# The conditioning-matrix front end of the MoE FFN kernel: row-wise gather straight to SBUF, on-chip block-diagonal assembly, more PE warm-up, and a different Pool weight-split instruction

A Trainium2 kernel in raw Bass, reviewed for correctness before it was run.

## The reference

~~~python
import numpy as np
import jax
import jax.numpy as jnp
def _softmax(x, axis=-1):
    return jax.nn.softmax(x, axis=axis)
def _gelu(x):
    return jax.nn.gelu(x, approximate=True)
def _silu(x):
    return jax.nn.silu(x)
def _sigmoid(x):
    return jax.nn.sigmoid(x)
def _layernorm(x, axis=-1, eps=1e-05):
    m = jnp.mean(x, axis=axis, keepdims=True)
    v = jnp.var(x, axis=axis, keepdims=True)
    return (x - m) / jnp.sqrt(v + eps)
def _scatter_add(tgt, idx, src, axis=0):
    return tgt.at[idx].add(src)
def _segment_sum(src, seg, n):
    return jax.ops.segment_sum(src, seg, n)
kernel_name = 'mk_adaln_ffn_d1_seqx_r8_3508ba'
def setup_inputs(seed: int=0):
    np.random.seed(seed)
    _w = jnp.asarray
    def _rec_inputs():
        import jax
        import jax.numpy as jnp
        _rk = jax.random.key(seed)
        x = -7.109e-05 + 0.9999 * jax.random.normal(jax.random.fold_in(_rk, 1), (32, 32, 256), jnp.float32)
        _lenS = 32 - jax.random.randint(jax.random.fold_in(_rk, 7), (32,), 0, max(1, 32 // 4) + 1, jnp.int32)
        _lenS2 = 32 - jax.random.randint(jax.random.fold_in(_rk, 8), (32,), 0, max(1, 32 // 4) + 1, jnp.int32)
        itok_B_1_198 = jax.random.randint(jax.random.fold_in(_rk, 11), (32,), 1, 199, jnp.int32)
        return (x, itok_B_1_198)
    x, itok_B_1_198 = _rec_inputs()
    def _L0_cond_setup():
        import jax, jax.numpy as jnp
        import numpy as np
        B, C, T = (128, 32, 256)
        S, D = (200, 32)
        key = jax.random.key(seed)
        k1, k2, k3 = jax.random.split(key, 3)
        x = jax.random.normal(k1, (B, C, T), dtype=jnp.float32)
        conditions = jax.random.randint(k2, (B,), 0, S, dtype=jnp.int64)
        weights = jax.random.normal(k3, (S, C, D), dtype=jnp.float32) / jnp.sqrt(jnp.float32(C))
        return {'x': x, 'conditions': conditions, 'weights': weights}
    _L0_cond_all = _L0_cond_setup()
    _L0_cond_in = {k: v for k, v in _L0_cond_all.items() if k in ('weights',)}
    del _L0_cond_all
    def _L0_ffn_setup():
        import jax, jax.numpy as jnp
        import numpy as np
        TOP_K = 4
        key = jax.random.key(seed)
        ks = jax.random.split(key, 8)
        B, S, D, E, H, HS = (2, 256, 256, 16, 128, 512)
        scaled = lambda k, shape, fan: jax.random.normal(k, shape, jnp.float32) * fan ** (-0.5)
        return {'x': jax.random.normal(ks[0], (B, S, D), jnp.float32), 'w_router': scaled(ks[1], (D, E), D), 'we1': scaled(ks[2], (E, D, H), D), 'we3': scaled(ks[3], (E, D, H), D), 'we2': scaled(ks[4], (E, H, D), H), 'ws1': scaled(ks[5], (D, HS), D), 'ws3': scaled(ks[6], (D, HS), D), 'ws2': scaled(ks[7], (HS, D), HS)}
    _L0_ffn_all = _L0_ffn_setup()
    _L0_ffn_in = {k: v for k, v in _L0_ffn_all.items() if k in ('w_router', 'we1', 'we3', 'we2', 'ws1', 'ws3', 'ws2')}
    del _L0_ffn_all
    return {'x': x, 'itok_B_1_198': itok_B_1_198, 'L0_cond_weights': _L0_cond_in['weights'], 'L0_ffn_w_router': _L0_ffn_in['w_router'], 'L0_ffn_we1': _L0_ffn_in['we1'], 'L0_ffn_we3': _L0_ffn_in['we3'], 'L0_ffn_we2': _L0_ffn_in['we2'], 'L0_ffn_ws1': _L0_ffn_in['ws1'], 'L0_ffn_ws3': _L0_ffn_in['ws3'], 'L0_ffn_ws2': _L0_ffn_in['ws2']}
def reference(x, itok_B_1_198, L0_cond_weights, L0_ffn_w_router, L0_ffn_we1, L0_ffn_we3, L0_ffn_we2, L0_ffn_ws1, L0_ffn_ws3, L0_ffn_ws2):
    import jax
    import jax.numpy as jnp
    def _L0_cond_ref(x, conditions, weights):
        import jax, jax.numpy as jnp
        import numpy as np
        B, C, T = (128, 32, 256)
        S, D = (200, 32)
        w = weights[conditions]
        return jnp.einsum('bct,bcd->bdt', x, w)
    def _L0_ffn_ref(x, w_router, we1, we3, we2, ws1, ws3, ws2):
        import jax, jax.numpy as jnp
        import numpy as np
        TOP_K = 4
        B, S, D = x.shape
        T = B * S
        E = w_router.shape[1]
        xt = x.reshape(T, D)
        probs = jax.nn.softmax(xt @ w_router, axis=-1)
        top_w, top_i = jax.lax.top_k(probs, TOP_K)
        top_w = top_w / jnp.sum(top_w, axis=-1, keepdims=True)
        cw = jnp.zeros((T, E), xt.dtype).at[jnp.arange(T)[:, None], top_i].add(top_w)
        g = jax.nn.silu(jnp.einsum('td,edh->teh', xt, we1)) * jnp.einsum('td,edh->teh', xt, we3)
        g = g * cw[:, :, None]
        moe_out = jnp.einsum('teh,ehd->td', g, we2)
        shared = jax.nn.silu(xt @ ws1) * (xt @ ws3) @ ws2
        k = TOP_K
        out = shared / (k + 1) + moe_out * (k / (k + 1))
        return out.reshape(B, S, D)
    x = x + _L0_ffn_ref(_L0_cond_ref(x, itok_B_1_198, L0_cond_weights), L0_ffn_w_router, L0_ffn_we1, L0_ffn_we3, L0_ffn_we2, L0_ffn_ws1, L0_ffn_ws3, L0_ffn_ws2)
    return x
_drawn_inputs = setup_inputs
def setup_inputs(seed=0):
    import zlib
    import numpy as np
    out = dict(_drawn_inputs(seed))
    spreads = {}
    factors = {}
    for name, (base, spread) in spreads.items():
        noise = np.random.default_rng([zlib.crc32(name.encode()), seed]).standard_normal(out[name].shape)
        drawn = base * np.exp(spread * noise) if base else spread * noise
        out[name] = jnp.asarray(drawn.astype(out[name].dtype))
    for name, factor in factors.items():
        out[name] = (out[name] * factor).astype(out[name].dtype)
    return out
~~~

## The kernel before

This version passed the check below.

~~~python
from contextlib import ExitStack
import numpy as np
import concourse.bass as bass
from concourse import mybir
ALU = mybir.AluOpType
ACT = mybir.ActivationFunctionType
AX = mybir.AxisListType
F32 = mybir.dt.float32
BF16 = mybir.dt.bfloat16
F32R = mybir.dt.float32r
I32 = mybir.dt.int32
U32 = mybir.dt.uint32
P = 128
TOP_K = 4
def adaln_ffn(nc, x, itok, cond_w, w_router, we1, we3, we2, ws1, ws3, ws2, out):
    B, C, D = x.shape
    E, _, H = we1.shape
    HS = ws1.shape[1]
    T = B * C
    KD = D // P
    TT = T // P
    Q = P // C
    HALF = T // 2
    TH = HALF // P
    NSH = HS // H
    UNITS = NSH + E
    WC = 2 * KD * H + D
    RAW = 4
    LEAD = 2
    WARM = 4
    POOL_E = 2
    NT = T * TOP_K // P + E
    PAIRS = NT // 2
    XW = D + 1
    NOWHERE = T * TOP_K
    RING = 4
    LAG = 3
    ZR = 2 * RING
    assert NSH == RAW and E % RAW == 0 and NT % ZR == 0 and H == P and D == 2 * H and HALF == 512 and TH == 4
    with ExitStack() as ctx:
        def sb(name, shape, dt=F32):
            return ctx.enter_context(nc.sbuf_tensor(name, shape, dt))
        def sem(name):
            return ctx.enter_context(nc.semaphore(name))
        cond_of = nc.dram_tensor("cond_of", [B, C * C], F32).ap()
        sent = nc.dram_tensor("sent", [NT * P, XW], F32).ap()
        result = nc.dram_tensor("result", [T * TOP_K, D], F32).ap()
        acc = sb("acc", [P, TT, D])
        itok_b = sb("itok_b", [B, 1], I32)
        cond_bd = sb("cond_bd", [P, TT, P])
        y_hi = sb("y_hi", [P, KD, T], F32R)
        y_lo = sb("y_lo", [P, KD, T], F32R)
        rows = sb("rows", [P, 2 * TT * XW])
        y_row = rows[:, :].rearrange("p (c t w) -> p c t w", c=2, w=XW)
        where_i = sb("where_i", [P, 2, TT], I32)
        wr = sb("wr", [P, KD, E])
        wr_pair = sb("wr_pair", [P, KD, 2, E], F32R)
        lgt = sb("lgt", [2 * E, T])
        ident = sb("ident", [P, P])
        w_raw = sb("w_raw", [P, RAW, WC])
        w_hi = sb("w_hi", [P, E, WC], F32R)
        w_lo = sb("w_lo", [P, E, WC], F32R)
        back_in = w_lo[:, :, :].rearrange("p e n -> p (e n)")[:, 0:TT * TOP_K * D].bitcast(F32).rearrange("p (t k d) -> p t k d", t=TT, k=TOP_K)
        sil = sb("sil", [P, 2, HALF])
        g = sb("g", [P, 2, HALF])
        g_hi = sb("g_hi", [P, 2, HALF], F32R)
        g_lo = sb("g_lo", [P, 2, HALF], F32R)
        xt = sb("xt", [P, RING, 2, XW])
        yo = sb("yo", [P, RING, 2, D])
        cond_b = yo[0:B, 0:2, :, :].rearrange("b r i d -> b (r i d)")
        warm = yo[:, RING - 1, :, :].rearrange("p i d -> p (i d)")
        dest_i = sb("dest_i", [P, PAIRS, 2], I32)
        lg = sb("lg", [P, TT, E])
        lmax = sb("lmax", [P, TT])
        prob = sb("prob", [P, TT, E])
        psumv = sb("psumv", [P, TT])
        prec = sb("prec", [P, TT])
        top_v = sb("top_v", [P, TT, 8])
        top_i = sb("top_i", [P, TT, 8], U32)
        top_f = sb("top_f", [P, TT, TOP_K])
        top_w = sb("top_w", [P, TT, TOP_K])
        top_s = sb("top_s", [P, TT])
        top_r = sb("top_r", [P, TT])
        iota_i = sb("iota_i", [P, E], I32)
        iota_e = sb("iota_e", [P, E])
        pick = sb("pick", [P, TT, TOP_K, E])
        picked = sb("picked", [P, TT, TOP_K, E])
        mask = sb("mask", [P, TT, E], BF16)
        tri = sb("tri", [P, P], BF16)
        ones = sb("ones", [P, P], BF16)
        tri_e = sb("tri_e", [P, E, E])
        fill_i = sb("fill_i", [P, TT], I32)
        fill = sb("fill", [P, TT])
        over = sb("over", [P, E, TT])
        tiles_e = sb("tiles_e", [P, E])
        before_e = sb("before_e", [P, E, E])
        base_e = sb("base_e", [P, E])
        end_e = sb("end_e", [P, E])
        slot_te = sb("slot_te", [P, TT, E])
        slot_i = sb("slot_i", [P, TT, TOP_K], I32)
        tile_i = sb("tile_i", [P, NT], I32)
        tile_f = sb("tile_f", [P, NT])
        ended = sb("ended", [1, NT, E])
        tile_e = sb("tile_e", [1, NT])
        tile_e_i = sb("tile_e_i", [1, PAIRS + 2, 4], I32)
        gate_ps = [ctx.enter_context(nc.psum_tensor(f"gate_ps{h}", [P, HALF], F32)) for h in range(2)]
        up_ps = [ctx.enter_context(nc.psum_tensor(f"up_ps{h}", [P, HALF], F32)) for h in range(2)]
        down_ps = [[ctx.enter_context(nc.psum_tensor(f"down_ps{h}{j}", [P, HALF], F32)) for j in range(2)]
                   for h in range(2)]
        y_ps = [[gate_ps[h], up_ps[h]] for h in range(2)]
        lgt_ps = [down_ps[1][j][0:2 * E, :] for j in range(2)]
        lg_ps = down_ps[1][1]
        rank_ps = down_ps[1][1]
        row_ps = [down_ps[0][0], down_ps[0][1], gate_ps[1], up_ps[1]]
        xt_ps, gu_ps, out_ps = ([b[:, :].rearrange("p (i d) -> p i d", i=2) for b in banks] for banks in (gate_ps, up_ps, down_ps[1]))
        gt_ps = [b[:, 0:2 * P].rearrange("p (i d) -> p i d", i=2) for b in down_ps[0]]
        tx = [y[:, :, 0:HALF].rearrange("p b (i d) -> p b i d", i=2) for y in (y_hi, y_lo)]
        tg = [v[:, :, 0:2 * P].rearrange("p b (i d) -> p b i d", i=2) for v in (g_hi, g_lo)]
        t_sil, t_gated = (v[:, :, 0:2 * P].rearrange("p b (i d) -> p b i d", i=2) for v in (sil, g))
        x_in = [sem(f"x_in{h}") for h in range(2)]
        itok_in = sem("itok_in")
        wr_in = sem("wr_in")
        const_done = sem("const_done")
        gathered = sem("gathered")
        zeroed = sem("zeroed")
        sent_zero = sem("sent_zero")
        cond_out = sem("cond_out")
        bd_zero = sem("bd_zero")
        bd_in = sem("bd_in")
        warm_ready = sem("warm_ready")
        cond_done = sem("cond_done")
        y_hi_done = sem("y_hi_done")
        y_lo_done = sem("y_lo_done")
        wr_hi_done = sem("wr_hi_done")
        wr_lo_done = sem("wr_lo_done")
        lgt_done = sem("lgt_done")
        lgt_out = sem("lgt_out")
        lg_done = sem("lg_done")
        row_done = sem("row_done")
        row_out = sem("row_out")
        where_done = sem("where_done")
        route = sem("route")
        exp_in = sem("exp_in")
        exp_done = sem("exp_done")
        mask_done = sem("mask_done")
        rank_done = sem("rank_done")
        slot_done = sem("slot_done")
        tile_e_done = sem("tile_e_done")
        token_sent = [sem(f"token_sent{k}") for k in range(TOP_K)]
        w_in = [sem(f"w_in{k}") for k in range(RAW)]
        lead_hi = sem("lead_hi")
        lead_split = sem("lead_split")
        pool_hi = sem("pool_hi")
        pool_split = sem("pool_split")
        late_hi = sem("late_hi")
        late_split = sem("late_split")
        gate_done = sem("gate_done")
        up_done = sem("up_done")
        silu_done = sem("silu_done")
        g_done = sem("g_done")
        g_hi_done = sem("g_hi_done")
        g_lo_done = sem("g_lo_done")
        down_done = sem("down_done")
        added = sem("added")
        xt_in = [sem(f"xt_in{r}") for r in range(RING)]
        t_turned = sem("t_turned")
        t_x_hi = sem("t_x_hi")
        t_x_lo = sem("t_x_lo")
        t_dest = sem("t_dest")
        t_gate_up = sem("t_gate_up")
        t_silu = sem("t_silu")
        t_g = sem("t_g")
        t_g_turned = sem("t_g_turned")
        t_g_hi = sem("t_g_hi")
        t_g_lo = sem("t_g_lo")
        t_down = sem("t_down")
        t_out = sem("t_out")
        result_out = [sem(f"result_out{r}") for r in range(RING)]
        back = [sem(f"back{t}") for t in range(TT)]
        combined = sem("combined")
        out_done = sem("out_done")
        x_tiles = x.rearrange("(g q) c t -> (q c) g t", q=Q)
        out_tiles = out.rearrange("(g q) c t -> (q c) g t", q=Q)
        def w_slot(u):
            return E - NSH + u
        def w13(w, slot, m, k):
            at = (k * 2 + m) * H
            return w[:, slot, at:at + H]
        def w2(w, slot):
            return w[:, slot, 2 * KD * H:WC]
        def of(w, e, a, b):
            return w[:, bass.ds(e, 1), a:b].rearrange("p a n -> p (a n)")
        def late_after(s):
            first = POOL_E + 2 * (s - POOL_E)
            return range(max(first, POOL_E), E if s == 2 * NSH - 1 else first + 2)
        def spread(v, n):
            return v.rearrange("p (a b) -> p a b", b=1).to_broadcast((v.shape[0], v.shape[1], n))
        def repeat(v, n):
            return v.rearrange("p (b a) -> p b a", b=1).to_broadcast((v.shape[0], n, v.shape[1]))
        START = LAG + RING
        LOOPS = (PAIRS - START) // RING
        def rounds(eng, body):
            def at(q, r):
                def pair(d):
                    a, b = (q, r - d) if r >= d else (q - 1, r - d + RING)
                    if isinstance(q, int) and not 0 <= RING * a + b < PAIRS:
                        return None
                    return a, b
                body(pair)
            for i in range(START):
                at(i // RING, i % RING)
            with eng.Fori(0, LOOPS) as m:
                for u in range(RING):
                    at(m + (START + u) // RING, (START + u) % RING)
            for i in range(START + LOOPS * RING, PAIRS + LAG):
                at(i // RING, i % RING)
        def number(pair):
            return RING * pair[0] + pair[1]
        def reused(pair):
            return not isinstance(pair[0], int) or pair[0] > 0
        block = ctx.enter_context(nc.Block())
        @block.sync
        def _(sp):
            sp.dma_start(itok_b[:, :], itok.rearrange("(b a) -> b a", a=1)).then_inc(itok_in, 16)
            for h in range(2):
                sp.dma_start(acc[:, TH * h:TH * h + TH, :], x_tiles[:, TH * h:TH * h + TH, :]).then_inc(x_in[h], 16)
            def load(k, s1, s3, s2):
                for m, s in enumerate((s1, s3)):
                    dst = w_raw[:, k, 0:2 * KD * H].rearrange("p (k m h) -> p k m h", k=KD, m=2)[:, :, m, :]
                    sp.dma_start(dst, s).then_inc(w_in[k], 16)
                sp.dma_start(w2(w_raw, k), s2).then_inc(w_in[k], 16)
            def load_expert(k, e):
                s1, s3 = (w.rearrange("e (k p) h -> e p k h", p=P)[bass.ds(e, 1)]
                          .rearrange("e p k h -> (e p) k h") for w in (we1, we3))
                load(k, s1, s3, we2[bass.ds(e, 1)].rearrange("e h d -> (e h) d"))
            for k in range(NSH):
                s1, s3 = (w.rearrange("(k p) (s h) -> s p k h", p=P, h=H)[k] for w in (ws1, ws3))
                load(k, s1, s3, ws2[k * H:(k + 1) * H, :])
            for k in range(LEAD):
                sp.wait_ge(lead_split, k + 1)
                load_expert(k, k)
            sp.wait_ge(zeroed, 2)
            sp.wait_ge(bd_in, 16 * Q)
            zero_rows = sent.rearrange("(p r) w -> p (r w)", p=P)
            for r in range(0, NT, ZR):
                sp.dma_start(zero_rows[:, r * XW:(r + ZR) * XW], xt[:, :, :, :].rearrange("p r i w -> p (r i w)")).then_inc(sent_zero, 16)
            for k in range(LEAD, RAW):
                sp.wait_ge(pool_split, k - LEAD + 1)
                load_expert(k, k)
            with sp.Fori(1, E // RAW) as i:
                for k in range(RAW):
                    sp.wait_ge(late_split, (i - 1) * RAW + k + 1)
                    load_expert(k, i * RAW + k)
            for k in range(TOP_K):
                sp.wait_ge(token_sent[k], 16 * TT)
            def load_pair(pair):
                t = pair(0)
                if t is None:
                    return
                if reused(t):
                    sp.wait_ge(t_dest, number(t) - RING + 1)
                src = sent.rearrange("(t i p) w -> t p i w", p=P, i=2)[bass.ds(number(t), 1)].rearrange("t p i w -> (t p) i w")
                sp.dma_start(xt[:, t[1], :, :], src).then_inc(xt_in[t[1]], 16)
            rounds(sp, load_pair)
            for r in range(RING):
                sp.wait_ge(result_out[r], 32 * len(range(r, PAIRS, RING)))
            for t in range(TT):
                src = result.rearrange("(t p k) d -> t p (k d)", p=P, k=TOP_K)[t]
                sp.dma_start(back_in[:, t, :, :].rearrange("p k d -> p (k d)"), src).then_inc(back[t], 16)
        @block.gpsimd
        def _(pool):
            pool.wait_ge(itok_in, 16)
            pool.indirect_dma_start(
                cond_b, None, cond_w.rearrange("s c d -> s (c d)"),
                bass.IndirectOffsetOnAxis(ap=itok_b[:, :], axis=0),
            ).then_inc(gathered, 16)
            pool.iota(iota_i[:, :], pattern=[[1, E]], base=0, channel_multiplier=0).then_inc(const_done, 1)
            pool.iota(fill_i[:, :], pattern=[[P, TT]], base=0, channel_multiplier=0).then_inc(const_done, 1)
            pool.iota(tile_i[:, :], pattern=[[1, NT]], base=0, channel_multiplier=0).then_inc(const_done, 1)
            pool.iota(where_i[:, :, :], pattern=[[1, 2], [TOP_K * P, TT]], base=-NOWHERE, channel_multiplier=TOP_K).then_inc(const_done, 1)
            pool.memset(ident[:, :], 1.0).then_inc(const_done, 1)
            pool.memset(tri[:, :], 1.0).then_inc(const_done, 1)
            pool.memset(tri_e[:, :, :], 1.0).then_inc(const_done, 1)
            pool.memset(ones[:, :], 1.0).then_inc(const_done, 1)
            pool.wait_ge(const_done, 8)
            pool.affine_select(out=ident[:, :], in_=ident[:, :], compare_op=ALU.is_equal, fill=0.0, base=0,
                               pattern=[[-1, P]], channel_multiplier=1).then_inc(const_done, 1)
            pool.affine_select(out=tri[:, :], in_=tri[:, :], compare_op=ALU.is_gt, fill=0.0, base=0,
                               pattern=[[1, P]], channel_multiplier=-1).then_inc(const_done, 1)
            pool.affine_select(out=tri_e[:, :, :], in_=tri_e[:, :, :], compare_op=ALU.is_gt, fill=0.0, base=0,
                               pattern=[[1, E], [-1, E]], channel_multiplier=0).then_inc(const_done, 1)
            pool.tensor_copy(y_row[:, :, :, D], where_i[:, :, :]).then_inc(where_done, 1)
            for n, (k, slot) in enumerate([(2, w_slot(2)), (3, w_slot(3)), (0, 0), (1, 1)]):
                pool.wait_ge(w_in[k], 48 * (n // 2 + 1))
                pool.tensor_copy(w_hi[:, slot, :], w_raw[:, k, :]).then_inc(pool_hi, 1)
                pool.wait_ge(pool_hi, n + 1)
                pool.tensor_tensor(w_lo[:, slot, :], w_raw[:, k, :], w_hi[:, slot, :].bitcast(F32), ALU.subtract).then_inc(pool_split, 1)
            pool.wait_ge(where_done, 1)
            pool.wait_ge(row_out, 8)
            pool.wait_ge(slot_done, 1)
            pool.wait_ge(sent_zero, 16 * len(range(0, NT, ZR)))
            for k in range(TOP_K):
                if k >= 2:
                    pool.wait_ge(token_sent[k - 2], 16 * TT)
                    pool.tensor_scalar(y_row[:, k % 2, :, D], y_row[:, k % 2, :, D], 2.0, 1.0, ALU.add, ALU.mult).then_inc(where_done, 1)
                    pool.wait_ge(where_done, k)
                for t in range(TT):
                    pool.indirect_dma_start(
                        sent, bass.IndirectOffsetOnAxis(ap=slot_i[:, t, k:k + 1], axis=0),
                        y_row[:, k % 2, t, :], None,
                    ).then_inc(token_sent[k], 16)
            for n in range(PAIRS):
                r = n % RING
                pool.wait_ge(t_dest, n + 1)
                pool.wait_ge(t_out, n + 1)
                for i in range(2):
                    pool.indirect_dma_start(
                        result, bass.IndirectOffsetOnAxis(ap=dest_i[:, n, i:i + 1], axis=0),
                        yo[:, r, i, :], None, bounds_check=NOWHERE - 1, oob_is_err=False,
                    ).then_inc(result_out[r], 16)
        @block.scalar
        def _(act):
            act.dma_start(wr[:, :, :], w_router.rearrange("(k p) e -> p k e", p=P)).then_inc(wr_in, 16)
            act.wait_ge(gathered, 16)
            act.dma_start(cond_of, cond_b).then_inc(cond_out, 16)
            act.wait_ge(bd_zero, 1)
            act.wait_ge(cond_out, 16)
            for q in range(Q):
                r = slice(q * C, (q + 1) * C)
                act.dma_start(cond_bd[r, :, r], cond_of.rearrange("(t q) (c d) -> q c t d", q=Q, c=C)[q]).then_inc(bd_in, 16)
            act.wait_ge(wr_in, 16)
            act.activation(wr_pair[:, :, 0, :], wr[:, :, :], ACT.Copy).then_inc(wr_hi_done, 1)
            def lead(k):
                act.wait_ge(w_in[k], 48)
                act.activation(w_hi[:, w_slot(k), :], w_raw[:, k, :], ACT.Copy).then_inc(lead_hi, 1)
            lead(0)
            lead(1)
            for h in range(2):
                act.wait_ge(cond_done, h + 1)
                for k in range(KD):
                    act.activation(y_hi[:, k, h * HALF:(h + 1) * HALF], y_ps[h][k][:, :], ACT.Copy).then_inc(y_hi_done, 1)
            for h in range(2):
                act.wait_ge(lgt_done, h + 1)
                act.activation(lgt[:, h * HALF:(h + 1) * HALF], lgt_ps[h], ACT.Copy).then_inc(lgt_out, 1)
            def copy_rows(j):
                act.wait_ge(row_done, j + 1)
                for c in range(2):
                    act.activation(y_row[:, c, 2 * j:2 * j + 2, 0:D], row_ps[j][:, :].rearrange("p (i d) -> p i d", i=2), ACT.Copy).then_inc(row_out, 1)
            copy_rows(0)
            act.wait_ge(exp_in, 1)
            act.activation(prob[:, :, :], lg[:, :, :], ACT.Exp).then_inc(exp_done, 1)
            for j in range(1, 4):
                copy_rows(j)
            def late(e):
                act.wait_ge(w_in[e % RAW], 48 * (e // RAW + 2))
                if e == POOL_E:
                    act.wait_ge(pool_split, 2 * LEAD)
                if e >= w_slot(0):
                    act.wait_ge(down_done, 2 * (e - w_slot(0) + 1))
                ins = act.activation(w_hi[:, e, :], w_raw[:, e % RAW, :], ACT.Copy)
                ins.then_inc(late_hi, POOL_E + 1 if e == POOL_E else 1)
            for s in range(2 * NSH):
                h = s % 2
                act.wait_ge(gate_done, s + 1)
                if s >= 2:
                    act.wait_ge(g_done, s - 1)
                act.activation(sil[:, h, :], gate_ps[h][:, :], ACT.Silu).then_inc(silu_done, 1)
                act.wait_ge(g_done, s + 1)
                if s >= 2:
                    act.wait_ge(down_done, s - 1)
                act.activation(g_hi[:, h, :], g[:, h, :], ACT.Copy).then_inc(g_hi_done, 1)
                for e in late_after(s):
                    late(e)
            def pair_round(pair):
                if t := pair(0):
                    n, b = number(t), t[1] % 2
                    act.wait_ge(t_turned, n + 1)
                    act.activation(tx[0][:, b, :, :], xt_ps[b], ACT.Copy).then_inc(t_x_hi, 1)
                if t := pair(1):
                    n, b = number(t), t[1] % 2
                    act.wait_ge(t_gate_up, n + 1)
                    act.activation(t_sil[:, b, :, :], gu_ps[b][:, :, 0:H], ACT.Silu).then_inc(t_silu, 1)
                if t := pair(2):
                    n, b = number(t), t[1] % 2
                    act.wait_ge(t_g_turned, n + 1)
                    act.activation(tg[0][:, b, :, :], gt_ps[b], ACT.Copy).then_inc(t_g_hi, 1)
                if t := pair(3):
                    n = number(t)
                    if reused(t):
                        act.wait_ge(result_out[t[1]], 32 * t[0])
                    act.wait_ge(t_down, n + 1)
                    act.activation(yo[:, t[1], :, :], out_ps[t[1] % 2], ACT.Copy).then_inc(t_out, 1)
            act.wait_ge(late_split, E)
            rounds(act, pair_round)
            for t in range(TT):
                act.wait_ge(combined, t + 1)
                act.dma_start(out_tiles[:, t, :], acc[:, t, :]).then_inc(out_done, 16)
            act.wait_ge(out_done, 16 * TT)
        @block.vector
        def _(dve):
            dve.memset(warm, 0.0).then_inc(warm_ready, 1)
            dve.memset(cond_bd[:, :, :], 0.0).then_inc(bd_zero, 1)
            dve.memset(xt[:, :, :, :], 0.0).then_inc(zeroed, 1)
            dve.memset(tile_e_i[:, :, :], 0).then_inc(zeroed, 1)
            dve.wait_ge(wr_hi_done, 1)
            dve.tensor_tensor(wr_pair[:, :, 1, :], wr[:, :, :], wr_pair[:, :, 0, :].bitcast(F32), ALU.subtract).then_inc(wr_lo_done, 1)
            dve.wait_ge(zeroed, 2)
            def rest_of_lead(k):
                dve.wait_ge(lead_hi, k + 1)
                dve.tensor_tensor(w_lo[:, w_slot(k), :], w_raw[:, k, :], w_hi[:, w_slot(k), :].bitcast(F32), ALU.subtract).then_inc(lead_split, 1)
            rest_of_lead(0)
            rest_of_lead(1)
            for h in range(2):
                for k in range(KD):
                    dve.wait_ge(y_hi_done, KD * h + k + 1)
                    r = slice(h * HALF, (h + 1) * HALF)
                    dve.tensor_tensor(y_lo[:, k, r], y_ps[h][k][:, :], y_hi[:, k, r].bitcast(F32), ALU.subtract).then_inc(y_lo_done, 1)
            def gated(s):
                h = s % 2
                dve.wait_ge(silu_done, s + 1)
                dve.wait_ge(up_done, s + 1)
                if s >= 2:
                    dve.wait_ge(g_hi_done, s - 1)
                    dve.wait_ge(g_lo_done, s - 1)
                dve.tensor_tensor(g[:, h, :], sil[:, h, :], up_ps[h][:, :], ALU.mult).then_inc(g_done, 1)
            done = [0]
            def step(ins):
                done[0] += 1
                ins.then_inc(route, 1)
            def chain(ins):
                step(ins)
                dve.wait_ge(route, done[0])
            dve.wait_ge(const_done, 11)
            step(dve.tensor_copy(iota_e[:, :], iota_i[:, :]))
            step(dve.tensor_copy(fill[:, :], fill_i[:, :]))
            step(dve.tensor_copy(tile_f[:, :], tile_i[:, :]))
            dve.wait_ge(lg_done, 1)
            lg_v = lg_ps[:, 0:TT * 2 * E].rearrange("p (t m e) -> p t m e", e=E, m=2)
            chain(dve.tensor_copy(lg[:, :, :], lg_v[:, :, 0, :]))
            chain(dve.tensor_tensor(lg[:, :, :], lg_v[:, :, 1, :], lg[:, :, :], ALU.add))
            chain(dve.tensor_reduce(lmax[:, :], lg[:, :, :], AX.X, ALU.max))
            dve.tensor_tensor(lg[:, :, :], lg[:, :, :], spread(lmax[:, :], E), ALU.subtract).then_inc(exp_in, 1)
            dve.wait_ge(exp_done, 1)
            chain(dve.tensor_reduce(psumv[:, :], prob[:, :, :], AX.X, ALU.add))
            chain(dve.reciprocal(prec[:, :], psumv[:, :]))
            chain(dve.tensor_tensor(prob[:, :, :], prob[:, :, :], spread(prec[:, :], E), ALU.mult))
            for t in range(TT):
                step(dve.max(top_v[:, t, :], prob[:, t, :]))
            dve.wait_ge(route, done[0])
            for t in range(TT):
                step(dve.max_index(top_i[:, t, :], top_v[:, t, :], prob[:, t, :]))
            dve.wait_ge(route, done[0])
            chain(dve.tensor_copy(top_f[:, :, :], top_i[:, :, 0:TOP_K]))
            chain(dve.tensor_tensor(pick[:, :, :, :].rearrange("p t k e -> p (t k) e"), repeat(iota_e[:, :], TT * TOP_K),
                                    spread(top_f[:, :, :].rearrange("p t k -> p (t k)"), E), ALU.is_equal))
            with nc.allow_low_precision(reason="0 and 1 are exact in bfloat16"):
                dve.tensor_reduce(mask[:, :, :], pick[:, :, :, :].rearrange("p t k e -> p t e k"), AX.X, ALU.add).then_inc(mask_done, 1)
            gated(0)
            chain(dve.tensor_reduce(top_s[:, :], top_v[:, :, 0:TOP_K], AX.X, ALU.add))
            chain(dve.reciprocal(top_r[:, :], top_s[:, :]))
            chain(dve.tensor_scalar(top_r[:, :], top_r[:, :], TOP_K / (TOP_K + 1.0), None, ALU.mult))
            step(dve.tensor_tensor(top_w[:, :, :], top_v[:, :, 0:TOP_K], spread(top_r[:, :], TOP_K), ALU.mult))
            dve.wait_ge(rank_done, 1)
            rank_v = rank_ps[:, 0:(TT + 1) * E].rearrange("p (t e) -> p t e", e=E)
            chain(dve.tensor_tensor(over[:, :, :], spread(rank_v[:, TT, :], TT), repeat(fill[:, :], E), ALU.is_gt))
            chain(dve.tensor_reduce(tiles_e[:, :], over[:, :, :], AX.X, ALU.add))
            chain(dve.tensor_tensor(before_e[:, :, :], tri_e[:, :, :], repeat(tiles_e[:, :], E), ALU.mult))
            chain(dve.tensor_reduce(base_e[:, :], before_e[:, :, :], AX.X, ALU.add))
            chain(dve.scalar_tensor_tensor(out=slot_te[:, :, :], in0=repeat(base_e[:, :], TT), scalar=float(P),
                                           in1=rank_v[:, 0:TT, :], op0=ALU.mult, op1=ALU.add))
            chain(dve.tensor_tensor(picked[:, :, :, :], pick[:, :, :, :],
                                    slot_te[:, :, :].rearrange("p t (a e) -> p t a e", a=1).to_broadcast((P, TT, TOP_K, E)), ALU.mult))
            with nc.allow_low_precision(reason="whole numbers"):
                dve.tensor_reduce(slot_i[:, :, :], picked[:, :, :, :], AX.X, ALU.add).then_inc(slot_done, 1)
            def experts_of_tiles():
                chain(dve.tensor_tensor(end_e[:, :], base_e[:, :], tiles_e[:, :], ALU.add))
                chain(dve.tensor_tensor(ended[:, :, :], repeat(end_e[0:1, :], NT), spread(tile_f[0:1, :], E), ALU.is_le))
                chain(dve.tensor_reduce(tile_e[:, :], ended[:, :, :], AX.X, ALU.add))
                pair_e = tile_e[:, :].rearrange("p (n i) -> p n i", i=2)
                dve.tensor_scalar(tile_e_i[:, 0:PAIRS, 0:2], pair_e, float(E - 1), None, ALU.min).then_inc(tile_e_done, 1)
                dve.tensor_scalar(tile_e_i[:, 2:PAIRS + 2, 2:4], pair_e, float(E - 1), None, ALU.min).then_inc(tile_e_done, 1)
            def late(e):
                dve.wait_ge(late_hi, e + 1)
                ins = dve.tensor_tensor(w_lo[:, e, :], w_raw[:, e % RAW, :], w_hi[:, e, :].bitcast(F32), ALU.subtract)
                ins.then_inc(late_split, POOL_E + 1 if e == POOL_E else 1)
            for s in range(2 * NSH):
                h = s % 2
                if s:
                    gated(s)
                dve.wait_ge(g_hi_done, s + 1)
                if s >= 2:
                    dve.wait_ge(down_done, s - 1)
                dve.tensor_tensor(g_lo[:, h, :], g[:, h, :], g_hi[:, h, :].bitcast(F32), ALU.subtract).then_inc(g_lo_done, 1)
                if s == 1:
                    experts_of_tiles()
                for e in late_after(s):
                    late(e)
            for h in range(2):
                dve.wait_ge(down_done, 2 * NSH - 1 + h)
                for j in range(2):
                    t = TH * h + 2 * j
                    dve.scalar_tensor_tensor(out=acc[:, t:t + 2, :], in0=down_ps[h][j][:, :].rearrange("p (i d) -> p i d", i=2),
                                             scalar=1.0 / (TOP_K + 1), in1=acc[:, t:t + 2, :], op0=ALU.mult, op1=ALU.add).then_inc(added, 1)
            def pair_round(pair):
                if t := pair(0):
                    n, r, b = number(t), t[1], t[1] % 2
                    dve.wait_ge(t_x_hi, n + 1)
                    dve.tensor_tensor(tx[1][:, b, :, :], xt_ps[b], tx[0][:, b, :, :].bitcast(F32), ALU.subtract).then_inc(t_x_lo, 1)
                    dest = dest_i[:, bass.ds(n, 1), :].rearrange("p a i -> p (a i)")
                    dve.tensor_scalar(dest, xt[:, r, :, D], float(NOWHERE), None, ALU.add).then_inc(t_dest, 1)
                if t := pair(1):
                    n, b = number(t), t[1] % 2
                    dve.wait_ge(t_silu, n + 1)
                    dve.tensor_tensor(t_gated[:, b, :, :], t_sil[:, b, :, :], gu_ps[b][:, :, H:2 * H], ALU.mult).then_inc(t_g, 1)
                if t := pair(2):
                    n, b = number(t), t[1] % 2
                    dve.wait_ge(t_g_hi, n + 1)
                    dve.tensor_tensor(tg[1][:, b, :, :], gt_ps[b], tg[0][:, b, :, :].bitcast(F32), ALU.subtract).then_inc(t_g_lo, 1)
            rounds(dve, pair_round)
            for t in range(0, TT, 2):
                for k in range(TOP_K):
                    for i in range(2):
                        if k == 0:
                            dve.wait_ge(back[t + i], 16)
                        else:
                            dve.wait_ge(route, done[0] if k == TOP_K - 1 and i else done[0] - 1)
                        ins = dve.scalar_tensor_tensor(out=acc[:, t + i, :], in0=back_in[:, t + i, k, :], scalar=top_w[:, t + i, k:k + 1],
                                                       in1=acc[:, t + i, :], op0=ALU.mult, op1=ALU.add)
                        if k < TOP_K - 1:
                            step(ins)
                        else:
                            ins.then_inc(combined, 1)
        @block.tensor
        def _(pe):
            pe.wait_ge(warm_ready, 1)
            for i in range(WARM):
                pe.matmul(row_ps[0][:, :], warm[:, 0:P], warm, start=True, stop=True)
            for h in range(2):
                pe.wait_ge(x_in[h], 16)
                pe.wait_ge(bd_in, 16 * Q)
                for t in range(TH * h, TH * h + TH):
                    for k in range(KD):
                        c = (t % TH) * P
                        last = pe.matmul(y_ps[h][k][:, c:c + P], acc[:, t, k * P:(k + 1) * P], cond_bd[:, t, :],
                                         start=True, stop=True)
                last.then_inc(cond_done, 1)
            pe.wait_ge(wr_hi_done, 1)
            pe.wait_ge(wr_lo_done, 1)
            for h in range(2):
                pe.wait_ge(y_hi_done, KD * (h + 1))
                pe.wait_ge(y_lo_done, KD * (h + 1))
                n = 0
                for k in range(KD):
                    for y in (y_hi, y_lo):
                        last = pe.matmul(lgt_ps[h], wr_pair[:, k, :, :].rearrange("p m e -> p (m e)"), y[:, k, h * HALF:(h + 1) * HALF],
                                         start=(n == 0), stop=(n == 2 * KD - 1))
                        n += 1
                last.then_inc(lgt_done, 1)
            def token_rows(j):
                for i in range(2):
                    last = pe.matmul(row_ps[j][:, i * D:(i + 1) * D], cond_bd[:, 2 * j + i, :], acc[:, 2 * j + i, :], start=True, stop=True)
                last.then_inc(row_done, 1)
            token_rows(0)
            pe.wait_ge(const_done, 11)
            pe.wait_ge(lgt_out, 2)
            for t in range(TT):
                last = pe.transpose(lg_ps[:, t * 2 * E:(t + 1) * 2 * E], lgt[:, t * P:(t + 1) * P], ident[0:2 * E, 0:2 * E])
            last.then_inc(lg_done, 1)
            for j in range(1, 4):
                token_rows(j)
            def ranks():
                pe.wait_ge(mask_done, 1)
                m = mask[:, :, :].rearrange("p t e -> p (t e)")
                pe.matmul(rank_ps[:, 0:TT * E], tri[:, :], m, start=True, stop=False, skip_group_check=True)
                for t in range(TT):
                    n = TT - t
                    last = pe.matmul(rank_ps[:, (t + 1) * E:(TT + 1) * E].rearrange("p (n e) -> p n e", e=E), ones[:, :],
                                     repeat(mask[:, t, :], n), start=False, stop=(t == TT - 1), skip_group_check=True)
                last.then_inc(rank_done, 1)
            def down(s):
                h, k = s % 2, w_slot(s // 2)
                pe.wait_ge(g_hi_done, s + 1)
                pe.wait_ge(g_lo_done, s + 1)
                if s < 2:
                    pe.wait_ge(row_out, 4)
                if s == 1:
                    pe.wait_ge(slot_done, 1)
                for j in range(2):
                    for i in range(2):
                        c = (2 * j + i) * P
                        for m, (a, b) in enumerate([(g_hi, w_hi), (g_hi, w_lo), (g_lo, w_hi)]):
                            last = pe.matmul(down_ps[h][j][:, i * D:(i + 1) * D], a[:, h, c:c + P], w2(b, k), start=(s < 2 and m == 0 and i == 0),
                                             stop=(s >= 2 * NSH - 2 and m == 2), skip_group_check=True)
                last.then_inc(down_done, 1)
            for s in range(2 * NSH):
                h, u = s % 2, s // 2
                if h == 0:
                    if u < LEAD:
                        pe.wait_ge(lead_split, u + 1)
                    else:
                        pe.wait_ge(pool_split, u - LEAD + 1)
                if s == 1:
                    ranks()
                    pe.wait_ge(row_out, 8)
                for m, (ps, free, ready) in enumerate([(gate_ps, silu_done, gate_done), (up_ps, g_done, up_done)]):
                    if s >= 2:
                        pe.wait_ge(free, s - 1)
                    n = 0
                    for kd in range(KD):
                        for a, b in [(w_hi, y_hi), (w_hi, y_lo), (w_lo, y_hi)]:
                            last = pe.matmul(ps[h][:, :], w13(a, w_slot(u), m, kd), b[:, kd, h * HALF:(h + 1) * HALF],
                                             start=(n == 0), stop=(n == 3 * KD - 1))
                            n += 1
                    last.then_inc(ready, 1)
                if s:
                    down(s - 1)
            down(2 * NSH - 1)
            def load_experts(at):
                registers = [pe.alloc_register(f"expert{len(loads)}_{i}") for i in range(4)]
                loads.append(at)
                pe.load(registers, tile_e_i[0:1, bass.ds(at, 1), :].rearrange("p a n -> p (a n)"))
                return [pe.snap(r, donate=True, min_val=0, max_val=E - 1) for r in registers]
            loads = []
            def pair_round(pair):
                if t := pair(0):
                    r, b = t[1], t[1] % 2
                    pe.wait_ge(xt_in[r], t[0] * 16 + 16)
                    for i in range(2):
                        for k in range(KD):
                            last = pe.transpose(xt_ps[b][:, i, k * P:(k + 1) * P], xt[:, r, i, k * P:(k + 1) * P], ident[:, :])
                    last.then_inc(t_turned, 1)
                if pair(1) or pair(3):
                    at = number(pair(1)) if pair(1) else number(pair(3)) + 2
                    experts = load_experts(at)
                if t := pair(1):
                    n, b = number(t), t[1] % 2
                    pe.wait_ge(t_x_lo, n + 1)
                    for i in range(2):
                        m = 0
                        for k in range(KD):
                            for a, w in [(0, w_hi), (1, w_hi), (0, w_lo)]:
                                last = pe.matmul(gu_ps[b][:, i, :], tx[a][:, b, i, k * P:(k + 1) * P], of(w, experts[i], k * 2 * H, (k + 1) * 2 * H),
                                                 start=(m == 0), stop=(m == 3 * KD - 1))
                                m += 1
                    last.then_inc(t_gate_up, 1)
                if t := pair(2):
                    n, b = number(t), t[1] % 2
                    pe.wait_ge(t_g, n + 1)
                    for i in range(2):
                        last = pe.transpose(gt_ps[b][:, i, :], t_gated[:, b, i, :], ident[:, :])
                    last.then_inc(t_g_turned, 1)
                if t := pair(3):
                    n, b = number(t), t[1] % 2
                    pe.wait_ge(t_g_lo, n + 1)
                    for i in range(2):
                        for m, (a, w) in enumerate([(0, w_hi), (1, w_hi), (0, w_lo)]):
                            last = pe.matmul(out_ps[b][:, i, :], tg[a][:, b, i, :], of(w, experts[2 + i], 2 * KD * H, WC), start=(m == 0), stop=(m == 2))
                    last.then_inc(t_down, 1)
            pe.wait_ge(tile_e_done, 2)
            pe.wait_ge(late_split, E)
            pe.wait_ge(added, 4)
            rounds(pe, pair_round)
    return nc
_INS = ["x", "itok_B_1_198", "L0_cond_weights", "L0_ffn_w_router", "L0_ffn_we1", "L0_ffn_we3", "L0_ffn_we2",
        "L0_ffn_ws1", "L0_ffn_ws3", "L0_ffn_ws2"]
def kernel(**inputs):
    import concourse.bacc as bacc
    from concourse.bass_utils import run_bass_kernel_spmd
    nc = bacc.Bacc("TRN2", target_bir_lowering=False, num_devices=1)
    arrays, args = {}, []
    for name in _INS:
        a = np.ascontiguousarray(inputs[name])
        arrays[f"in_{name}"] = a
        args.append(nc.dram_tensor(f"in_{name}", a.shape, mybir.dt.from_np(a.dtype), kind="ExternalInput").ap())
    out = nc.dram_tensor("out", inputs["x"].shape, F32, kind="ExternalOutput").ap()
    adaln_ffn(nc, *args, out)
    return run_bass_kernel_spmd(nc, [arrays], core_ids=[0]).results[0]["out"]
~~~

## The change

The change removes the DRAM round trip that built the block-diagonal conditioning matrices. Pool now makes a channel iota and VectorE turns it, with a broadcast token list, into row indices. Eight indirect DMAs then fetch `cond_w` rows directly into `cond_g`, and VectorE copies them half by half onto the diagonal of `cond_bd`, so the first matmuls can start after half the gathers. Warm-up grows to 14 matmuls, and Pool forms `w_hi` by adding a zeroed stretch of `xt` instead of copying.

~~~diff
--- before.py
+++ after.py
@@ -26,9 +26,9 @@
     UNITS = NSH + E
     WC = 2 * KD * H + D
     RAW = 4
     LEAD = 2
-    WARM = 4
+    WARM = 14
     POOL_E = 2
     NT = T * TOP_K // P + E
     PAIRS = NT // 2
     XW = D + 1
@@ -41,13 +41,16 @@
         def sb(name, shape, dt=F32):
             return ctx.enter_context(nc.sbuf_tensor(name, shape, dt))
         def sem(name):
             return ctx.enter_context(nc.semaphore(name))
-        cond_of = nc.dram_tensor("cond_of", [B, C * C], F32).ap()
         sent = nc.dram_tensor("sent", [NT * P, XW], F32).ap()
         result = nc.dram_tensor("result", [T * TOP_K, D], F32).ap()
         acc = sb("acc", [P, TT, D])
-        itok_b = sb("itok_b", [B, 1], I32)
+        itok_all = sb("itok_all", [P, B], I32)
+        chan = sb("chan", [P, Q])
+        chan_i = sb("chan_i", [P, Q], I32)
+        gather_idx = sb("gather_idx", [P, TT], I32)
+        cond_g = sb("cond_g", [P, TT, C])
         cond_bd = sb("cond_bd", [P, TT, P])
         y_hi = sb("y_hi", [P, KD, T], F32R)
         y_lo = sb("y_lo", [P, KD, T], F32R)
         rows = sb("rows", [P, 2 * TT * XW])
@@ -66,10 +69,9 @@
         g_hi = sb("g_hi", [P, 2, HALF], F32R)
         g_lo = sb("g_lo", [P, 2, HALF], F32R)
         xt = sb("xt", [P, RING, 2, XW])
         yo = sb("yo", [P, RING, 2, D])
-        cond_b = yo[0:B, 0:2, :, :].rearrange("b r i d -> b (r i d)")
-        warm = yo[:, RING - 1, :, :].rearrange("p i d -> p (i d)")
+        warm = yo[:, 0, :, :].rearrange("p i d -> p (i d)")
         dest_i = sb("dest_i", [P, PAIRS, 2], I32)
         lg = sb("lg", [P, TT, E])
         lmax = sb("lmax", [P, TT])
         prob = sb("prob", [P, TT, E])
@@ -119,15 +121,15 @@
         t_sil, t_gated = (v[:, :, 0:2 * P].rearrange("p b (i d) -> p b i d", i=2) for v in (sil, g))
         x_in = [sem(f"x_in{h}") for h in range(2)]
         itok_in = sem("itok_in")
         wr_in = sem("wr_in")
+        iota_done = sem("iota_done")
         const_done = sem("const_done")
-        gathered = sem("gathered")
+        idx_done = sem("idx_done")
+        gathered = [sem(f"gathered{h}") for h in range(2)]
         zeroed = sem("zeroed")
         sent_zero = sem("sent_zero")
-        cond_out = sem("cond_out")
-        bd_zero = sem("bd_zero")
-        bd_in = sem("bd_in")
+        bd_done = sem("bd_done")
         warm_ready = sem("warm_ready")
         cond_done = sem("cond_done")
         y_hi_done = sem("y_hi_done")
         y_lo_done = sem("y_lo_done")
@@ -180,8 +182,9 @@
         combined = sem("combined")
         out_done = sem("out_done")
         x_tiles = x.rearrange("(g q) c t -> (q c) g t", q=Q)
         out_tiles = out.rearrange("(g q) c t -> (q c) g t", q=Q)
+        cond_rows = cond_w.rearrange("s c d -> (s c) d")
         def w_slot(u):
             return E - NSH + u
         def w13(w, slot, m, k):
             at = (k * 2 + m) * H
@@ -220,9 +223,9 @@
             return not isinstance(pair[0], int) or pair[0] > 0
         block = ctx.enter_context(nc.Block())
         @block.sync
         def _(sp):
-            sp.dma_start(itok_b[:, :], itok.rearrange("(b a) -> b a", a=1)).then_inc(itok_in, 16)
+            sp.dma_start(itok_all[:, :], itok.rearrange("(a b) -> a b", a=1).to_broadcast((P, B))).then_inc(itok_in, 16)
             for h in range(2):
                 sp.dma_start(acc[:, TH * h:TH * h + TH, :], x_tiles[:, TH * h:TH * h + TH, :]).then_inc(x_in[h], 16)
             def load(k, s1, s3, s2):
                 for m, s in enumerate((s1, s3)):
@@ -239,9 +242,9 @@
             for k in range(LEAD):
                 sp.wait_ge(lead_split, k + 1)
                 load_expert(k, k)
             sp.wait_ge(zeroed, 2)
-            sp.wait_ge(bd_in, 16 * Q)
+            sp.wait_ge(gathered[1], 16 * TH)
             zero_rows = sent.rearrange("(p r) w -> p (r w)", p=P)
             for r in range(0, NT, ZR):
                 sp.dma_start(zero_rows[:, r * XW:(r + ZR) * XW], xt[:, :, :, :].rearrange("p r i w -> p (r i w)")).then_inc(sent_zero, 16)
             for k in range(LEAD, RAW):
@@ -268,13 +271,9 @@
                 src = result.rearrange("(t p k) d -> t p (k d)", p=P, k=TOP_K)[t]
                 sp.dma_start(back_in[:, t, :, :].rearrange("p k d -> p (k d)"), src).then_inc(back[t], 16)
         @block.gpsimd
         def _(pool):
-            pool.wait_ge(itok_in, 16)
-            pool.indirect_dma_start(
-                cond_b, None, cond_w.rearrange("s c d -> s (c d)"),
-                bass.IndirectOffsetOnAxis(ap=itok_b[:, :], axis=0),
-            ).then_inc(gathered, 16)
+            pool.iota(chan_i[:, :], pattern=[[-C, Q]], base=0, channel_multiplier=1).then_inc(iota_done, 1)
             pool.iota(iota_i[:, :], pattern=[[1, E]], base=0, channel_multiplier=0).then_inc(const_done, 1)
             pool.iota(fill_i[:, :], pattern=[[P, TT]], base=0, channel_multiplier=0).then_inc(const_done, 1)
             pool.iota(tile_i[:, :], pattern=[[1, NT]], base=0, channel_multiplier=0).then_inc(const_done, 1)
             pool.iota(where_i[:, :, :], pattern=[[1, 2], [TOP_K * P, TT]], base=-NOWHERE, channel_multiplier=TOP_K).then_inc(const_done, 1)
@@ -289,11 +288,19 @@
                                pattern=[[1, P]], channel_multiplier=-1).then_inc(const_done, 1)
             pool.affine_select(out=tri_e[:, :, :], in_=tri_e[:, :, :], compare_op=ALU.is_gt, fill=0.0, base=0,
                                pattern=[[1, E], [-1, E]], channel_multiplier=0).then_inc(const_done, 1)
             pool.tensor_copy(y_row[:, :, :, D], where_i[:, :, :]).then_inc(where_done, 1)
+            pool.wait_ge(idx_done, Q)
+            for t in range(TT):
+                pool.indirect_dma_start(
+                    cond_g[:, t, :], None, cond_rows,
+                    bass.IndirectOffsetOnAxis(ap=gather_idx[:, t:t + 1], axis=0),
+                ).then_inc(gathered[t // TH], 16)
+            pool.wait_ge(zeroed, 2)
+            zeros = xt[:, :, :, :].rearrange("p r i w -> p (r i w)")[:, 0:WC]
             for n, (k, slot) in enumerate([(2, w_slot(2)), (3, w_slot(3)), (0, 0), (1, 1)]):
                 pool.wait_ge(w_in[k], 48 * (n // 2 + 1))
-                pool.tensor_copy(w_hi[:, slot, :], w_raw[:, k, :]).then_inc(pool_hi, 1)
+                pool.tensor_tensor(w_hi[:, slot, :], w_raw[:, k, :], zeros, ALU.add).then_inc(pool_hi, 1)
                 pool.wait_ge(pool_hi, n + 1)
                 pool.tensor_tensor(w_lo[:, slot, :], w_raw[:, k, :], w_hi[:, slot, :].bitcast(F32), ALU.subtract).then_inc(pool_split, 1)
             pool.wait_ge(where_done, 1)
             pool.wait_ge(row_out, 8)
@@ -320,15 +327,8 @@
                     ).then_inc(result_out[r], 16)
         @block.scalar
         def _(act):
             act.dma_start(wr[:, :, :], w_router.rearrange("(k p) e -> p k e", p=P)).then_inc(wr_in, 16)
-            act.wait_ge(gathered, 16)
-            act.dma_start(cond_of, cond_b).then_inc(cond_out, 16)
-            act.wait_ge(bd_zero, 1)
-            act.wait_ge(cond_out, 16)
-            for q in range(Q):
-                r = slice(q * C, (q + 1) * C)
-                act.dma_start(cond_bd[r, :, r], cond_of.rearrange("(t q) (c d) -> q c t d", q=Q, c=C)[q]).then_inc(bd_in, 16)
             act.wait_ge(wr_in, 16)
             act.activation(wr_pair[:, :, 0, :], wr[:, :, :], ACT.Copy).then_inc(wr_hi_done, 1)
             def lead(k):
                 act.wait_ge(w_in[k], 48)
@@ -398,19 +398,34 @@
             act.wait_ge(out_done, 16 * TT)
         @block.vector
         def _(dve):
             dve.memset(warm, 0.0).then_inc(warm_ready, 1)
-            dve.memset(cond_bd[:, :, :], 0.0).then_inc(bd_zero, 1)
+            dve.wait_ge(iota_done, 1)
+            dve.tensor_copy(chan[:, :], chan_i[:, :]).then_inc(route, 1)
+            dve.wait_ge(route, 1)
+            dve.wait_ge(itok_in, 16)
+            for q in range(Q):
+                r = slice(q * C, (q + 1) * C)
+                dve.tensor_scalar(gather_idx[r, :], itok_all[r, q::Q], float(C), chan[r, q:q + 1], ALU.mult, ALU.add).then_inc(idx_done, 1)
+            dve.memset(cond_bd[:, :, :], 0.0).then_inc(zeroed, 1)
             dve.memset(xt[:, :, :, :], 0.0).then_inc(zeroed, 1)
             dve.memset(tile_e_i[:, :, :], 0).then_inc(zeroed, 1)
             dve.wait_ge(wr_hi_done, 1)
             dve.tensor_tensor(wr_pair[:, :, 1, :], wr[:, :, :], wr_pair[:, :, 0, :].bitcast(F32), ALU.subtract).then_inc(wr_lo_done, 1)
-            dve.wait_ge(zeroed, 2)
+            dve.wait_ge(zeroed, 3)
+            def block_diagonal(h):
+                dve.wait_ge(gathered[h], 16 * TH)
+                for q in range(Q):
+                    r = slice(q * C, (q + 1) * C)
+                    t = slice(TH * h, TH * h + TH)
+                    dve.tensor_copy(cond_bd[r, t, r], cond_g[r, t, :]).then_inc(bd_done, 1)
             def rest_of_lead(k):
                 dve.wait_ge(lead_hi, k + 1)
                 dve.tensor_tensor(w_lo[:, w_slot(k), :], w_raw[:, k, :], w_hi[:, w_slot(k), :].bitcast(F32), ALU.subtract).then_inc(lead_split, 1)
             rest_of_lead(0)
+            block_diagonal(0)
             rest_of_lead(1)
+            block_diagonal(1)
             for h in range(2):
                 for k in range(KD):
                     dve.wait_ge(y_hi_done, KD * h + k + 1)
                     r = slice(h * HALF, (h + 1) * HALF)
@@ -422,9 +437,9 @@
                 if s >= 2:
                     dve.wait_ge(g_hi_done, s - 1)
                     dve.wait_ge(g_lo_done, s - 1)
                 dve.tensor_tensor(g[:, h, :], sil[:, h, :], up_ps[h][:, :], ALU.mult).then_inc(g_done, 1)
-            done = [0]
+            done = [1]
             def step(ins):
                 done[0] += 1
                 ins.then_inc(route, 1)
             def chain(ins):
@@ -536,9 +551,9 @@
             for i in range(WARM):
                 pe.matmul(row_ps[0][:, :], warm[:, 0:P], warm, start=True, stop=True)
             for h in range(2):
                 pe.wait_ge(x_in[h], 16)
-                pe.wait_ge(bd_in, 16 * Q)
+                pe.wait_ge(bd_done, Q * (h + 1))
                 for t in range(TH * h, TH * h + TH):
                     for k in range(KD):
                         c = (t % TH) * P
                         last = pe.matmul(y_ps[h][k][:, c:c + P], acc[:, t, k * P:(k + 1) * P], cond_bd[:, t, :],
~~~

## The check

The check is the build for the chip, then a run in the instruction-level simulator with its race detector on. The run must end, and the outputs must be finite and agree with the reference within bounds. The ways it can end:

A. it passes
B. a data race: two accesses to the same memory (SBUF, PSUM or DRAM) that nothing orders, a PSUM bank conflict among them
C. a semaphore race: a wait that different increments can meet, or an increment or clear that is not ordered with a wait and can change what the wait sees
D. deadlock or hang: instructions wait on each other for ever, whether the build finds the cycle, the simulator stops, or the run times out
E. NaN or inf turns up in an output or on the way
F. wrong values: finite, but they differ from the reference by more than the check allows
G. a read of memory that was never written or still holds another tile's data, or an access out of bounds
H. the build refuses the kernel: no space, an operand or instruction that the hardware rules do not allow, or a check of the builder such as low-precision accumulation
I. the chip stops the program with an error

## The review, before the run

**Indices.** `chan_i` has pattern `[[-C, Q]]` with channel multiplier 1, so it holds p − 32j. On rows `r` of block q, column q is therefore c = 0..31. `itok_all[r, q::Q]` picks b = q, q+4, …, q+28, which is 8 = TT elements with b = tQ + q. The result is itok·32 + c, at most 198·32+31 = 6367 of 6400 rows and exact in fp32. It matches `"s c d -> (s c) d"`, and the tile order matches `x_tiles`. The old layout `(t q) (c d) -> q c t d` gives the same matrix.

**Index ordering.** `chan_i` is guarded by `iota_done`. `chan` is read back on VectorE only after `dve.wait_ge(route, 1)`, and `itok_all` after `itok_in` 16. Pool waits `idx_done` for Q = 4, which equals the four increments.

**`route` counts.** The extra increment is absorbed by `done = [1]`, so every later `wait_ge(route, done[0])` still equals its real total. `const_done` stays at 8, then 11, because the new iota uses its own semaphore.

**Gather to matmul.** `gathered[t // TH]` gets 4·16 = 64 per half, and both waiters ask for `16 * TH` = 64, so no partial DMA count can satisfy them. The `cond_bd` memset comes before the diagonal copies through `dve.wait_ge(zeroed, 3)`. `bd_done` rises by 4 per half and PE waits `Q * (h + 1)`. `token_rows` comes later on PE, so it is covered too.

**`zeroed`.** It now has three increments: `cond_bd`, `xt`, `tile_e_i`. SP and Pool wait for 2. VectorE is a strict FIFO (the Trainium skill's PSUM page), so 2 means `cond_bd` and `xt` are done, and `xt` is what both need. The kernel already relied on intermediate values of one engine's increments, for example `y_hi_done`.

**`xt` as the zero operand.** `zeros` spans 768 of 2056 elements, all written by the memset. The danger is SP's `load_pair` overwriting `xt` while Pool still reads it. The last Pool split raises `pool_split` to 4, and ACT's `late(POOL_E)` waits for `2 * LEAD` = 4. That feeds `late_hi`, then `late_split`, which SP waits on inside its `Fori` before any `load_pair`. The zero-fill DMAs only read `xt`.

**`warm` moved to `yo[:, 0]`.** `cond_b` is gone, so nothing else uses this space early. ACT first writes it after `t_down`, which PE raises after the warm-up matmuls in program order. The 14 matmuls write `row_ps[0]`, and `token_rows(0)` starts that bank afresh.

**Deadlock.** VectorE now waits for `gathered[0]` between the two lead splits. Pool issues those gathers before its weight loop. They need only `idx_done`, which VectorE signals earlier, and `itok_in`. SP's wait on `gathered[1]` comes after `lead_split` 2, and nothing the gathers need comes from SP after that point. No cycle.

**Numerics.** `w_raw + 0` written to an F32R tile rounds as the copy did. The neighbouring `w_lo` subtract already used Pool `tensor_tensor` with F32R output.

**Space and operand rules.** Summing the SBUF tensors gives about 208,230 bytes per partition before and about 209,440 after. The Trainium skill's SBUF page leaves about 208 KiB (212,992 bytes), so roughly 3.5 KiB remain. The sliced operands start at partitions 0, 32, 64 and 96, with input and pointer scalar in the same quadrant. The VectorE page's rule on inputs in different quadrants is not touched.

**Least trust.** The build-time forms new to this kernel: the stepped slice `q::Q`, the DRAM `to_broadcast((P, B))`, and `tensor_scalar` with one immediate and one pointer scalar on int32 input. Each looks legal: the DMA source may repeat, and pointer and immediate scalars are separate operands. The reuse of `xt` comes next, and is closed by the `late_split` chain above.

Chances: A 0.87, B 0.03, C 0.02, D 0.01, E 0.01, F 0.02, G 0.01, H 0.03, I 0.00.

Forecast: A

## The result

The version passed the check.

## Why

The run settles that the new front end builds, ends, raises no race and gives values within the check's bounds. The explanation below is read from the code. No run shows a variant with one part removed, so each slip described is "not run".

**Row indices.** `chan_i` holds p − 32j, so `chan[r, q:q + 1]` is the channel 0..31 inside block q. `itok_all[r, q::Q]` picks the eight tokens q, q+4, …, q+28, one per tile. The largest index is 198·32 + 31 = 6367, below the 6400 rows of `cond_rows`. A contiguous slice in place of `q::Q` would put another token's matrix on the diagonal, giving finite but wrong values.

**Gather to matmul.** `gathered[t // TH]` receives four DMAs of 16 per half. `dve.wait_ge(gathered[h], 16 * TH)` asks for all 64, so no mix of partial completions can meet it. The diagonal copies follow the clearing of `cond_bd` because of `dve.wait_ge(zeroed, 3)`. PE waits on `pe.wait_ge(bd_done, Q * (h + 1))`, which is 4 and then 8. A wait of `Q` in both halves would let PE read tiles 4 to 7 while they were still being copied.

**The value 2 on `zeroed`.** The increments come in the order `cond_bd`, `xt`, `tile_e_i`. Pool and SP both read `xt` after waiting for 2, and the second increment is the one for `xt`. With the `cond_bd` memset first and the `xt` memset moved to last, the same wait would pass before `xt` was cleared.

**`xt` as the zero operand.** Pool reads `zeros` until its last split, and SP later overwrites `xt` in `load_pair`. The fourth `pool_split` increment releases `late(POOL_E)` on ACT through `act.wait_ge(pool_split, 2 * LEAD)`. Then `late_hi` and `late_split` follow, and SP waits on `late_split` in its `Fori` before any pair is loaded. The zero-fill DMAs also read `xt`. Pool waits for all of `sent_zero` before it scatters, and SP waits for every `token_sent` before `load_pair`.

**Semaphore totals.** The conversion of `chan_i` adds one to `route`, and `done = [1]` accounts for it. With `done = [0]`, every later `chain` would wait for one increment too few and could read its operand before it was written. The new iota signals `iota_done`, not `const_done`. On `const_done` it would make nine increments before `pool.wait_ge(const_done, 8)` and twelve before the waits for 11, so both could pass one instruction early.

**Warm-up buffer.** `warm` now lies in `yo[:, 0]`. The gather no longer lands in `yo`, and ACT first writes it after `t_down`, which PE raises after the warm-up matmuls.

**Split numerics.** The low part is `w_raw` minus the stored `w_hi`, so it takes up the rounding the add gives the high part, to within its own float32r rounding. As long as the matmul uses the stored `w_hi` unchanged, the new add need not round exactly as the copy did.

**No cycle.** VectorE waits for `gathered[0]` after raising `idx_done`, and Pool issues the gathers before its weight loop. The gathers need nothing from a later line of VectorE or SP.

The evidence does not settle whether the change is faster, by how much the outputs agree with the reference, or whether the Pool add and the old copy give equal bits.

## On a chip

A simulator pass leaves open how Pool's add into a float32r tile rounds on silicon, whether the stepped int32 `tensor_scalar` behaves the same there, and what 14 warm-up matmuls do for the clock. Nothing shown was run on a chip.

## The review in hindsight

The forecast was right. The deciding steps were the counts: 64 against `16 * TH`, `Q * (h + 1)` against four copies per half, `done = [1]` against the extra `route` increment, and the chain from `pool_split` to `late_split` that orders Pool's reads of `xt` before `load_pair`.

Two closures were thinner than the rest. "The zero-fill DMAs only read `xt`" does not order those reads against the overwrite in `load_pair`; the code does that through `sent_zero` on Pool and `token_sent` on SP. "`w_raw + 0` written to an F32R tile rounds as the copy did" was backed only by the neighbouring `w_lo` subtract, which shows that Pool's `tensor_tensor` already wrote such a tile, not that it rounds as the copy does. The stronger argument is that `w_lo` is formed from the stored `w_hi`, so equal rounding is not required.

The place named as deserving least trust, the build-time forms such as `q::Q` and the DRAM broadcast, was a fair choice: the change introduces them, and the code printed before does not show that the builder accepts them.

## What to carry to other kernels

When a change adds an increment to a semaphore that others already wait on, recount every wait and check which instruction each intermediate value stands for. When a buffer gains a second use, such as a staging area serving as a zero operand, follow the chain from its last reader to its next writer, DMA reads included. When several DMAs in flight together share one semaphore, wait for their full total: the Trainium skill's page "DMA: Bandwidth & Descriptors" says an intermediate value does not tell which bytes have landed.
